# A change to a kernel

A Trainium2 kernel in raw Bass. Each change is traced through the code before it is run; then its result is given, and at the end why.

## The inputs

From the reference program:

~~~python
kernel_name = 'mk_recurrent_d1_jaxref_r4_ee35cf'
_drawn_inputs = setup_inputs
def setup_inputs(seed: int=0):
    np.random.seed(seed)
    _w = jnp.asarray
    def _L0_attn_setup():
        import jax, jax.numpy as jnp
        import numpy as np
        N_HEADS = 16
        ROPE_BASE = 10000.0
        def _rope(x):
            B, L, H, Dh = x.shape
            half = Dh // 2
            inv_freq = 1.0 / ROPE_BASE ** (jnp.arange(0, half, dtype=jnp.float32) / half)
            ang = jnp.arange(L, dtype=jnp.float32)[:, None] * inv_freq[None, :]
            cos = jnp.concatenate([jnp.cos(ang), jnp.cos(ang)], axis=-1).astype(x.dtype)
            sin = jnp.concatenate([jnp.sin(ang), jnp.sin(ang)], axis=-1).astype(x.dtype)
            cos = cos[None, :, None, :]
            sin = sin[None, :, None, :]
            x1, x2 = (x[..., :half], x[..., half:])
            rot = jnp.concatenate([-x2, x1], axis=-1)
            return x * cos + rot * sin
        key = jax.random.key(seed)
        k1, k2, k3 = jax.random.split(key, 3)
        B, L, D = (2, 512, 256)
        x = jax.random.normal(k1, (B, L, D), dtype=jnp.float32)
        w_qkv = jax.random.normal(k2, (3 * D, D), dtype=jnp.float32) * D ** (-0.5)
        w_out = jax.random.normal(k3, (D, D), dtype=jnp.float32) * D ** (-0.5)
        return {'x': x, 'w_qkv': w_qkv, 'w_out': w_out}
    _L0_attn_in = _L0_attn_setup()
    def _L0_ffn_setup():
        import jax, jax.numpy as jnp
        import numpy as np
        B, S, H, E, D = (4, 1024, 256, 8, 64)
        key = jax.random.key(seed)
        k0, k1, k2, k3, k4 = jax.random.split(key, 5)
        scale_h = 1.0 / np.sqrt(H)
        scale_d = 1.0 / np.sqrt(D)
        return {'x': jax.random.normal(k0, (B, S, H), dtype=jnp.float32), 'gate_w': jax.random.normal(k1, (E, H), dtype=jnp.float32) * scale_h, 'wg': jax.random.normal(k2, (E, H, D), dtype=jnp.float32) * scale_h, 'wu': jax.random.normal(k3, (E, H, D), dtype=jnp.float32) * scale_h, 'wd': jax.random.normal(k4, (E, D, H), dtype=jnp.float32) * scale_d}
    _L0_ffn_in = _L0_ffn_setup()
    _d = {'L0_attn_x': _L0_attn_in['x'], 'L0_attn_w_qkv': _L0_attn_in['w_qkv'], 'L0_attn_w_out': _L0_attn_in['w_out'], 'L0_ffn_gate_w': _L0_ffn_in['gate_w'], 'L0_ffn_wg': _L0_ffn_in['wg'], 'L0_ffn_wu': _L0_ffn_in['wu'], 'L0_ffn_wd': _L0_ffn_in['wd']}
    _x0 = _d['L0_attn_x']
    _d['L0_attn_x'] = jax.random.normal(jax.random.fold_in(jax.random.key(seed), 1), (2, 2048, 256), dtype=_x0.dtype)
    del _x0
    return _d
def setup_inputs(seed=0):
    import zlib
    import numpy as np
    out = dict(_drawn_inputs(seed))
    spreads = {}
    factors = {}
    for name, (base, spread) in spreads.items():
        noise = np.random.default_rng([zlib.crc32(name.encode()), seed]).standard_normal(out[name].shape)
        drawn = base * np.exp(spread * noise) if base else spread * noise
        out[name] = jnp.asarray(drawn.astype(out[name].dtype))
    for name, factor in factors.items():
        out[name] = (out[name] * factor).astype(out[name].dtype)
    return out
~~~

## The kernel

This version passes the check below. Parts that the changes do not touch are left out, as marked.

~~~python
import concourse.bass as bass
from concourse import mybir
from contextlib import ExitStack
def layer_kernel(nc, x_in, w_in, wout_in, wg_in, wu_in, wd_in, rope_in, ident_in, rank_in, out):
    F32, BF16, F32R = mybir.dt.float32, mybir.dt.bfloat16, mybir.dt.float32r
    ALU, ACT, AX = mybir.AluOpType, mybir.ActivationFunctionType, mybir.AxisListType
    B, L, D = 2, 2048, 256
    H, DH = 16, 16
    E, DE = 8, 64
    P = 128
    NT = B * L // P
    GT = 4
    NG = NT // GT
    W = GT * P
    KC = D // P
    KB = L // P
# ... lines 17 to 28 left out
    FB = 3
# ... lines 30 to 33 left out
    NPART = 2
    KR = 3 * DH
    KS = KR + NPART
    ABASE = 64
    HM = 2 * KC
    NM = NPART * HM
    NH = B * H
    QT = L // W
    SCALE = DH ** -0.5
    EPS = 1e-5
    NC = B * KC
    NR = 4
    CP = NH // 2 // NC
    LOADS = 6
    CUTS = 4
    NBB = 3
    PVB = 3
    AB = 4
# ... lines 52 to 55 left out
    with ctx:
        def sb(name, shape, dt=F32):
            return ctx.enter_context(nc.sbuf_tensor(name, shape, dt))
        def sem(name):
            return ctx.enter_context(nc.semaphore(name))
        parts_d = nc.dram_tensor("parts_d", (NPART, 2, B * D, L), F32, kind="Internal").ap()
        onum_d = nc.dram_tensor("onum_d", (B * D, L), F32, kind="Internal").ap()
        orec_d = nc.dram_tensor("orec_d", (NH, L), F32, kind="Internal").ap()
        xs_d = nc.dram_tensor("xs_d", (NF * P, D), F32, kind="Internal").ap()
        ys_d = nc.dram_tensor("ys_d", (NF * P, D), F32, kind="Internal").ap()
        x_sb = sb("x_sb", [P, NT, D])
        v_sb = sb("v_sb", [P, NT, D])
        gate = sb("gate", [P, NT, D])
        turn = sb("turn", [P, NT, 2 * DH])
        ident = sb("ident", [P, P])
# ... lines 71 to 76 stand in the diff
        table_in = sb("table_in", [P, 3])
        qs = [sb(f"qs{i}", [P, L]) for i in range(2)]
        ks = [sb(f"ks{i}", [P, L]) for i in range(2)]
        ARENA = 18800
        arena = sb("arena", [P, ARENA])
        at = [0]
        def cut(shape, dt=F32):
# ... lines 84 to 87 left out
            flat = arena[:, at[0]:at[0] + words]
            at[0] += words
            assert at[0] <= ARENA
# ... lines 91 to 96 left out
        w_sb = cut([KC, QK + VG])
        xnT = [cut([KC, W]) for _ in range(2)]
# ... lines 99 to 104 left out
        rope = cut([NT, 3 * DH // 2])
        GROUPS_END = at[0]
        at[0] = 0
        onum = cut([NC, L])
        orec = cut([L])
        HEADS_AT = at[0]
        assert HEADS_AT >= GROUPS_END
        at[0] = 0
        wgu = cut([KC, E, 2 * DE])
        wd2 = cut([E, D])
        xs = [cut([FG, D]) for _ in range(XR)]
        xsT = [cut([KC, P]) for _ in range(2)]
# ... lines 117 to 121 left out
        assert at[0] <= HEADS_AT
        at[0] = HEADS_AT
# ... lines 124 to 126 left out
        mrow = cut([NPART * KB])
        spread = [cut([L // P]) for _ in range(2)]
        wo_sb = cut([KC, D])
        res_at = at[0]
        prob = [cut([L]) for _ in range(2)]
        pst = [prob[i].rearrange("p (m t) -> p m t", m=NM) for i in range(2)]
        after_prob, at[0] = at[0], res_at
        res = [cut([2, D]) for _ in range(NR)]
        assert at[0] <= after_prob
        at[0] = after_prob
        vst = [cut([KB, 32]) for _ in range(2)]
        osb = [cut([W]) for _ in range(2)]
        zeros_at = at[0]
        zeros = cut([ZR, D])
        after_zeros, at[0] = at[0], zeros_at
# ... lines 142 to 148 left out
        assert at[0] <= after_zeros
        at[0] = after_zeros
# ... lines 151 to 161 left out
        ps = ctx.enter_context(nc.psum_tensor("ps", [P, 8, 512], F32))
        def bank_b(i):
            return ps[:, i, :].bitcast(BF16)
        x_loaded = [sem(f"x_loaded{i}") for i in range(len(XCUT) - 1)]
        first_loaded = sem("first_loaded")
# ... lines 167 to 209 left out
        first_ones = sem("first_ones")
# ... lines 211 to 213 left out
        a_loaded = [sem(f"a_loaded{i}") for i in range(2)]
        half_loaded = sem("half_loaded")
        e_scored = sem("e_scored")
        e_reduced = sem("e_reduced")
        a_scored = [sem(f"a_scored{i}") for i in range(2)]
        a_reduced = [sem(f"a_reduced{i}") for i in range(2)]
# ... lines 220 to 227 stand in the diff
        o_stored = [sem(f"o_stored{i}") for i in range(2)]
        spread_in = [sem(f"spread_in{i}") for i in range(2)]
        rec_ready = [sem(f"rec_ready{i}") for i in range(2)]
# ... lines 231 to 245 stand in the diff
        from_one = [*pv_done, *exp_done, *o_out, *o_stored, *a_reduced, *spread_in, *rec_stored]
# ... lines 247 to 257 stand in the diff
            for i, (q_part, k_part) in enumerate(((0, 0), (0, 1), (1, 0))):
                at = base + i * DH
                eng.dma_start(qstack[at:at + DH, cols], parts_d[q_part, 0, rows, cols]).then_inc(done, 16)
                eng.dma_start(kstack[at:at + DH, cols], parts_d[k_part, 1, rows, cols]).then_inc(done, 16)
        @block.sync
        def _(sp):
            for i, (lo, hi) in enumerate(zip(XCUT, XCUT[1:])):
                sp.dma_start(x_sb[:, lo:hi, :], x_v[:, lo:hi, :]).then_inc(x_loaded[i], 16)
# ... lines 266 to 270 left out
            for p in range(NT // 2):
                b, t = divmod(p, KB // 2)
                sp.wait_ge(pt_out, 2 * p + 2)
                for m in range(NPART * 2):
                    a, qk = divmod(m, 2)
                    sp.dma_start(parts_d[a, qk, b * D:(b + 1) * D, t * 2 * P:(t + 1) * 2 * P].rearrange(
                        "(c p) t -> p c t", p=P),
                        pst[p % 2][:, m * KC:(m + 1) * KC, :]).then_inc(parts_stored[p % 2], 16)
                for i in range(2 * p, min(2 * p + 2, NF // ZR)):
                    clear_rows(i)
# ... lines 281 to 287 stand in the diff
                    for i in range(2):
                        sp.wait_ge(parts_stored[i], PSTORES * NT // 8)
                    stack_loads(sp, 0, qs[0], ks[0], ABASE, a_loaded[0], slice(L // 2, L))
                    stack_loads(sp, 0, qs[0], ks[0], 0, loaded[0], slice(L // 2, L))
                if p == NT // 4 + 1:
                    stack_loads(sp, 1, qs[1], ks[1], ABASE, a_loaded[1])
                if p == NT // 4 + 2:
                    stack_loads(sp, 1, qs[1], ks[1], 0, loaded[1])
            def load_a(head, s):
                stack_loads(sp, head, qs[s], ks[s], ABASE, a_loaded[s])
            def load(head, s):
                stack_loads(sp, head, qs[s], ks[s], 0, loaded[s])
            def shift(head, s):
                sp.wait_ge(mrow_ready, head + 1)
# ... lines 302 to 307 stand in the diff
                sp.dma_start(spread[s], osb[s][0:P:32, :]).then_inc(spread_in[s], 16)
                for c in range(QT):
                    sp.dma_start(onum_d[bass.ds(head * DH, DH), c * W:(c + 1) * W],
                                 osb[s][32 * c + 1:32 * c + 1 + DH, :]).then_inc(o_stored[s], 16)
            def store_inverse(head, s, pi):
# ... lines 313 to 318 stand in the diff
                if m:
                    sp.wait_ge(chunk_weighed, m)
                for s in range(2):
                    sp.wait_ge(o_stored[s], past(16 * QT * (m * CP + p1)))
                sp.dma_start(onum[rows, m, :], onum_d[m * P + rows.start:m * P + rows.stop, :]).then_inc(chunk_loaded, 16)
                for s in range(2):
                    sp.wait_ge(rec_stored[s], past(16 * (m * CP + p1)))
                src = orec_d[heads, :].unsqueeze(1).to_broadcast([(p1 - p0) * 2, DH, L])
                sp.dma_start(orec[rows, :], src).then_inc(chunk_loaded, 16)
# ... lines 328 to 341 left out
            def load_experts():
                sp.wait_ge(won_ready, 1)
                for k in range(KC):
                    for i, src in enumerate((wg_in, wu_in)):
                        sp.dma_start(wgu[:, k, :, i * DE:(i + 1) * DE],
                                     src[:, k, :].rearrange("p (e f) -> p e f", f=DE)).then_inc(expert_weights, 16)
# ... lines 348 to 355 left out
            def pair(pi, between=None):
                for s in range(2):
                    n = pi * 2 + s
                    known = isinstance(n, int)
                    if not known or n + 1 < NH:
                        shift(n + 1, 1 - s)
                    if not known or n + 3 < NH:
                        sp.wait_ge(a_scored[1], n * KB + KB)
# ... lines 364 to 374 stand in the diff
            sp.wait_ge(rows_sorted, 16 * NT)
            for g in range(XR):
                load_sorted(g)
            pair(FB - 1, experts)
            for m in range(NC):
                peeled = 2 * (m == NC - 1)
                with sp.Fori(max(m * CP, FB), (m + 1) * CP - peeled) as pi:
                    pair(pi)
                if m == 0:
                    for i in range(XR):
                        sp.wait_ge(y_stored[i], 16 * len(range(i, NF // FG, XR)))
                if not peeled:
                    load_chunk(m, 0, CP)
# ... lines 388 to 394 stand in the diff
        @block.scalar
        def _(act):
            for dst, src in ((ident[:], ident_in), (w_sb, w_in)):
                act.dma_start(dst, src).then_inc(first_loaded, 16)
            for dst, src in ((rope, rope_in), (rank[:], rank_in)):
                act.dma_start(dst, src).then_inc(weights_loaded, 16)
            act.dma_start(wo_sb, wout_in).then_inc(wo_loaded, 16)
            def root(k):
                ts = slice(XCUT[k], XCUT[k + 1])
# ... lines 404 to 416 left out
            def xt_copy(n, i):
# ... lines 418 to 420 left out
                nc.scalar.copy(xnT[n % 2][:, :, i * 2 * P:(i + 1) * 2 * P],
                               ps[:, 4, :].rearrange("p (k t) -> p k t", k=KC)).then_inc(xt_out, 1)
            def qkv_copy(t):
# ... lines 424 to 427 left out
                nc.scalar.copy(qk_s[t % GT], ps[:, o, :])
                nc.scalar.copy(v_sb[:, t:t + 1, :], ps[:, o + 1, 0:D].unsqueeze(1))
                nc.scalar.copy(logits[:, t, :], ps[:, o + 1, D:VG]).then_inc(qkv_out, 1)
            def high_part(t):
# ... lines 432 to 435 left out
                nc.scalar.copy(pst[p % 2][:, 0:HM, half * P:(half + 1) * P].bitcast(F32R),
                               ps[:, 5, :].rearrange("p (m t) -> p m t", m=HM)).then_inc(hi_out, 1)
# ... lines 438 to 459 left out
            def sums_out(s, pi):
                act.wait_ge(pv_done[1], past(pi * KB + (s + 1) * NB2))
                act.wait_ge(spread_in[s], past(pi * 16))
                act.wait_ge(o_stored[s], past(pi * (16 * QT)))
                nc.scalar.copy(osb[s], ps[:, PVB, :]).then_inc(o_out[s], 1)
            def turned_out(i):
# ... lines 466 to 468 left out
                nc.scalar.copy(xsT[i % 2], ps[:, AB, 0:D].rearrange("p (k t) -> p k t", k=KC)).then_inc(xs_out, 1)
            def experts():
                sums_out(1, FB - 1)
                turned_out(0)
                for i in range(NF + 2):
                    if i + 1 < NF:
                        turned_out(i + 1)
                    if i < NF:
# ... lines 477 to 479 left out
                        nc.scalar.activation(hr[i % 2], ps[:, AB + 1 + i % 2, 0:DE], ACT.Relu).then_inc(relu_done, 1)
                    if i >= 2:
# ... lines 482 to 484 left out
                            act.wait_ge(y_stored[g % XR], g // XR * 16)
                        nc.scalar.activation(ysb[g % XR][:, z, :], ps[:, AB + 3, 0:D], ACT.Silu).then_inc(y_out, 1)
                act.wait_ge(xs_out, NF)
                nc.scalar.activation(xsT[0][:, 0, 0:1], xsT[0][:, 0, 0:1], ACT.Exp)
            def exps(pi, s, first):
# ... lines 490 to 496 stand in the diff
                        if isinstance(pi, int) and pi == 0 and s == 0 and kb == 0 and c == 2:
                            act.wait_ge(counts_done, 1)
                            nc.scalar.copy(counts, ps[:, PVB, 0:2 * E]).then_inc(counts_out, 1)
                        if kb == 0 and c == QT - 1 and not first:
                            sums_out(1 - s, pi - 1 + s)
            exps(0, 0, True)
            exps(0, 1, False)
            for pi in range(1, FB):
                for s in range(2):
                    exps(pi, s, False)
# ... lines 507 to 515 stand in the diff
                act.dma_start(out_v[:, 2 * n:2 * n + 2, :], res[n % NR]).then_inc(res_stored[n % NR], 16)
            for i in range(NR):
                act.wait_ge(res_stored[i], 16 * B * ENDT // NR)
        @block.vector
        def _(dve):
            base, count = [0], [0]
            def link(ins, wait=True):
                count[0] += 1
                ins.then_inc(dve_step, 1)
                if wait:
                    dve.wait_ge(dve_step, base[0] + count[0])
            def statistics(lo, hi):
                for t in range(lo, hi):
                    nc.vector.bn_stats(stats[:, t, :], x_sb[:, t, :]).then_inc(stats_done, 1)
            def moments(k):
                ts = slice(XCUT[k], XCUT[k + 1])
                dve.wait_ge(stats_done, ts.stop)
                link(nc.vector.tensor_tensor(mean[:, ts], stats[:, ts, 1], stats[:, ts, 4], ALU.add))
                link(nc.vector.tensor_scalar(mean[:, ts], mean[:, ts], 0.5, None, ALU.mult))
                link(nc.vector.tensor_tensor(tmp[:, 0, ts], stats[:, ts, 1], stats[:, ts, 4], ALU.subtract))
                link(nc.vector.tensor_tensor(tmp[:, 0, ts], tmp[:, 0, ts], tmp[:, 0, ts], ALU.mult))
                link(nc.vector.tensor_tensor(tmp[:, 1, ts], stats[:, ts, 2], stats[:, ts, 5], ALU.add))
                link(nc.vector.tensor_scalar(tmp[:, 1, ts], tmp[:, 1, ts], 1.0 / D, EPS, ALU.mult, ALU.add))
                nc.vector.scalar_tensor_tensor(out=tmp[:, 2, ts], in0=tmp[:, 0, ts], scalar=0.25, in1=tmp[:, 1, ts],
                                               op0=ALU.mult, op1=ALU.add).then_inc(var_ready, 1)
            def inverse(k):
                ts = slice(XCUT[k], XCUT[k + 1])
                dve.wait_ge(std_ready, k + 1)
                link(nc.vector.reciprocal(rstd[:, ts], tmp[:, 3, ts]))
                nc.vector.scalar_tensor_tensor(out=shift_x[:, ts], in0=mean[:, ts], scalar=-1.0, in1=rstd[:, ts],
                                               op0=ALU.mult, op1=ALU.mult).then_inc(norm_ready, 1)
            dve.wait_ge(counters_set, 1)
            nc.vector.memset(table_in[:, 0:1], 0.0).then_inc(table_set, 1)
            for k in range(2):
# ... lines 550 to 553 left out
                if k == 0:
                    for j in range(GT):
                        ins = nc.vector.tensor_scalar(gate[:, j, :], x_sb[:, j, :], mean[:, j:j + 1], rstd[:, j:j + 1],
                                                      ALU.subtract, ALU.mult)
# ... lines 558 to 565 left out
            def rotate(t):
                heads = QK // DH
# ... lines 568 to 570 left out
                full = [P, heads, 2, DH]
                nc.vector.tensor_tensor(rab[t % 2].rearrange("p (h w d) -> p h w d", w=2, d=DH),
                                        qk_s[t % GT].rearrange("p (h o d) -> p h o d", o=1, d=DH).to_broadcast(full),
                                        turn[:, t:t + 1, :].rearrange("p o (w d) -> p o w d", w=2).to_broadcast(full),
                                        ALU.mult).then_inc(rotated, 1)
            def low_part(t):
                dve.wait_ge(hi_out, t + 1)
                p, half = divmod(t, 2)
                here = slice(half * P, (half + 1) * P)
                nc.vector.tensor_tensor(pst[p % 2][:, HM:NM, here].bitcast(F32R),
                                        ps[:, 5, :].rearrange("p (m t) -> p m t", m=HM),
                                        pst[p % 2][:, 0:HM, here], ALU.subtract).then_inc(pt_out, 1)
            def reduce_early(n, t, u):
                dve.wait_ge(e_scored, n + 1)
                nc.vector.tensor_reduce(most[0][:, t, u:u + 1], ps[:, 6:8, :], AX.XY, ALU.max).then_inc(e_reduced, 1)
# ... lines 586 to 609 left out
            def reduce(t, head_slot, tile, u):
                dve.wait_ge(a_scored[u], t + (1 - KB))
                nc.vector.tensor_reduce(most[head_slot][:, tile, u:u + 1], ps[:, AB + 2 * u:AB + 2 + 2 * u, :], AX.XY,
                                        ALU.max).then_inc(a_reduced[u], 1)
            def cut_maxima(k, head, head_slot, slot_before=None, uses=None):
                if k == 0:
                    if isinstance(head, int) and head == 0:
                        dve.wait_ge(e_reduced, NU)
                    else:
                        for u in range(2):
                            dve.wait_ge(a_reduced[u], past(head * KB))
                    link(nc.vector.tensor_reduce(best_m, most[head_slot], AX.X, ALU.max), wait=False)
                else:
                    dve.wait_ge(dve_step, base[0] + count[0])
                if k == 1:
                    link(nc.vector.tensor_copy(mpart[:, 0:KB].bitcast(F32R), best_m), wait=False)
# ... lines 626 to 628 left out
                elif k == 3:
                    if uses is not None:
                        dve.wait_ge(shift_loaded[slot_before], uses)
                    nc.vector.transpose(mrow, mpart).then_inc(mrow_ready, 1)
# ... lines 633 to 637 left out
            def choose():
# ... lines 639 to 644 left out
                nc.vector.tensor_tensor(won, hit, best_l.unsqueeze(2).to_broadcast(full), ALU.is_equal).then_inc(won_ready, 1)
# ... lines 646 to 662 left out
            def experts_of_tiles(k):
                end = ends[(E.bit_length() - 1) % 2][:, E:2 * E - 1]
                by_8 = expert_f.rearrange("p (g z) -> p g z", z=FP)
                if k == 0:
                    route(nc.vector.tensor_tensor(past_end, tile_no.unsqueeze(2).to_broadcast([P, NE, E - 1]),
                                                  end.unsqueeze(1).to_broadcast([P, NE, E - 1]), ALU.is_ge))
                elif k == 1:
                    route(nc.vector.tensor_reduce(expert_f, past_end, AX.X, ALU.add))
                elif k == 2:
                    route(nc.vector.tensor_tensor(by_8, by_8, places.unsqueeze(1).to_broadcast([P, NE // FP, FP]), ALU.mult))
# ... lines 673 to 676 left out
            base[0], count[0] = SETUP_STEPS, 0
# ... lines 678 to 684 left out
            assert count[0] == CUTS - 1
            def invert(s, n):
                dve.wait_ge(spread_in[s], past(n * 16))
                nc.vector.reciprocal(spread[s], spread[s]).then_inc(rec_ready[s], 1)
            def step(pi, last_pair, s, kb):
                g = pi * (2 * KB) + (s * KB + kb)
                ahead = kb + AHEAD - KB
                coming = not (last_pair and s == 1)
                if kb == 1 and s == 0 and isinstance(pi, int) and pi == 0:
                    assign()
                elif kb == 1 and isinstance(pi, int) and pi < FB:
                    experts_of_tiles(pi * 2 + s - 1)
                if kb == 4:
                    invert(1 - s, pi + s)
# ... lines 699 to 704 left out
            def pair(pi, last_pair):
                for s in range(2):
                    for kb in range(KB):
                        step(pi, last_pair, s, kb)
            def experts():
                for i in range(NF + 1):
                    if i < NF:
                        dve.wait_ge(relu_done, i + 1)
                        nc.vector.tensor_tensor(hu[i % 2], hr[i % 2], ps[:, AB + 1 + i % 2, DE:2 * DE], ALU.mult).then_inc(hu_ready, 1)
# ... lines 714 to 718 left out
                        nc.vector.tensor_tensor(inter[i % 2][:, 0:DE], hu[i % 2], hr[i % 2],
                                                ALU.mult).then_inc(inter_ready, 1)
                    if i >= 1:
# ... lines 722 to 724 left out
                        nc.vector.tensor_copy(interT[(i - 1) % 2], ps[:, PVB, 0:P]).then_inc(inter_out, 1)
            for pi in range(FB):
                base[0], count[0] = pi * (2 * (CUTS - 1)) + (SETUP_STEPS + CUTS - 1), 0
                pair(pi, False)
                assert count[0] == 2 * (CUTS - 1)
            experts()
            with dve.Fori(FB, NP - 1) as pi:
                base[0], count[0] = pi * (2 * (CUTS - 1)) + (SETUP_STEPS + CUTS - 1), 0
                pair(pi, False)
# ... lines 734 to 749 stand in the diff
                    if n >= NR:
                        dve.wait_ge(res_stored[n % NR], 16 * (n // NR))
                    link(nc.vector.tensor_tensor(res[n % NR], ps[:, n % 4, :].rearrange("p (t d) -> p t d", d=D),
                                                 gate[:, 2 * n:2 * n + 2, :], ALU.mult))
                    nc.vector.tensor_tensor(res[n % NR], res[n % NR], x_sb[:, 2 * n:2 * n + 2, :],
                                            ALU.add).then_inc(res_ready[n % NR], 1)
        @block.gpsimd
        def _(pool):
# ... lines 758 to 771 left out
            for z in range(FP):
                nc.gpsimd.memset(places[:, z:z + 1], float(E ** z))
            for i in range(2):
                nc.gpsimd.memset(held[i][:, 0:KB, :], 0.0)
            for s in range(2):
                ins = nc.gpsimd.memset(vst[s], 1.0)
# ... lines 778 to 789 stand in the diff
                    pool.wait_ge(pt_done, t - 1)
                turned = rab[t % 2].rearrange("p (h w a d) -> p h w a d", w=2, a=2, d=DH // 2)
                out = rq[t % 2].rearrange("p (h a d) -> p h a d", a=2, d=DH // 2)
                for a in range(2):
                    TT(out[:, :, a, :], turned[:, :, 0, a, :], turned[:, :, 1, 1 - a, :], ALU.add).then_inc(rope_done, 1)
# ... lines 795 to 809 left out
            def place(so_far):
                pool.wait_ge(off_ready, 1)
                full = [P, NT, E]
                step(TT(hit, so_far[:, KB:, :], off.unsqueeze(1).to_broadcast(full), ALU.add))
                step(TT(hit, hit, won, ALU.mult))
                for n in (4, 2):
                    step(TT(hit[:, :, 0:n], hit[:, :, 0:n], hit[:, :, n:2 * n], ALU.add))
                step(TT(pos_f.unsqueeze(2), hit[:, :, 0:1], hit[:, :, 1:2], ALU.add))
# ... lines 818 to 820 left out
            def scatter(lo, hi):
                for t in range(lo, hi):
# ... lines 823 to 826 left out
            def collect(lo, hi):
                if lo == 0:
# ... lines 829 to 831 left out
                for t in range(lo, hi):
# ... lines 833 to 836 left out
            def stage(b, j, s, pi):
                pool.wait_ge(o_out[s], past(pi))
                h = j * 2 + s
                pool.wait_ge(consts_ready, 1)
                nc.gpsimd.tensor_copy(vst[s][:, :, 1:1 + DH],
                                      v_sb[:, b * KB:(b + 1) * KB, bass.ds(h * DH, DH)]).then_inc(v_staged[s], 1)
            def weigh(m):
                pool.wait_ge(chunk_loaded, 16 * 2 * (m + 1))
                nc.gpsimd.tensor_tensor(onum[:, m, :], onum[:, m, :], orec, ALU.mult).then_inc(chunk_weighed, 1)
# ... lines 846 to 863 left out
            for pi in range(2, FB):
                for s in range(2):
                    stage(0, pi, s, pi)
            for s in range(2):
                stage(0, FB, s, FB)
            collect(0, SC)
            stage(0, FB + 1, 0, FB + 1)
            collect(SC, 2 * SC)
            stage(0, FB + 1, 1, FB + 1)
            collect(2 * SC, NT)
            for m in range(1, NC):
                b, first = divmod(m * CP, H // 2)
                skip = max(0, FB + 2 - m * CP)
                with pool.Fori(first + skip, first + CP) as j:
# ... lines 878 to 883 stand in the diff
            pe.wait_ge(first_loaded, 16 * 2)
            def turn_x(n, i):
                pe.wait_ge(xn_ready, n + 1)
                if n or i:
                    pe.wait_ge(xt_out, n * 2 + i)
                for j in range(2 * i, 2 * i + 2):
                    for k in range(KC):
                        last = nc.tensor.transpose(ps[:, 4, (2 * k + j % 2) * P:(2 * k + j % 2 + 1) * P],
                                                   gate[:, n * GT + j, k * P:(k + 1) * P], ident[:])
                last.then_inc(xt_done, 1)
            def qkv(t):
# ... lines 895 to 900 left out
                for k in range(KC):
                    xt = xnT[n % 2][:, k, j * P:(j + 1) * P]
                    nc.tensor.matmul(ps[:, o, :], xt, w_sb[:, k, 0:QK], start=(k == 0), stop=(k == KC - 1))
                    last = nc.tensor.matmul(ps[:, o + 1, 0:VG], xt, w_sb[:, k, QK:QK + VG],
                                            start=(k == 0), stop=(k == KC - 1))
                last.then_inc(qkv_done, 1)
            def turn_q(t):
# ... lines 908 to 910 left out
                for q in range(HM):
                    last = nc.tensor.transpose(ps[:, 5, q * P:(q + 1) * P], rq[t % 2][:, q * P:(q + 1) * P], ident[:])
                last.then_inc(pt_done, 1)
            def score_early(n, t, u):
# ... lines 915 to 921 left out
                for h, base in enumerate((ABASE, 0)):
                    last = nc.tensor.matmul(ps[:, 6 + h, :], qs[0][base:base + KR, t * P:(t + 1) * P].bitcast(F32R),
                                            ks[0][base:base + KR, (2 * u + h) * W:(2 * u + h + 1) * W].bitcast(F32R),
# ... lines 925 to 947 left out
            def score_a(t, head_slot, tile, c):
                u, half = divmod(c, 2)
                if half == 0:
                    pe.wait_ge(a_reduced[u], past(t - KB))
                ins = nc.tensor.matmul(ps[:, AB + c, :], qs[head_slot][ABASE:ABASE + KR, tile * P:(tile + 1) * P].bitcast(F32R),
                                       ks[head_slot][ABASE:ABASE + KR, c * W:(c + 1) * W].bitcast(F32R), start=True, stop=True)
# ... lines 954 to 970 stand in the diff
                                            prob[kb % 2][:, c * W + lo:c * W + hi],
                                            start=(kb == 0 and half == 0), stop=(kb == KB - 1 and half == 1))
                if half:
                    last.then_inc(pv_done[kb % 2], 1)
            pe.wait_ge(pt_out, NT)
# ... lines 976 to 978 left out
            for t in range(KB, AHEAD):
                if t == AHEAD - 1:
                    pe.wait_ge(loaded[0], 16 * LOADS)
                    pe.wait_ge(shift_loaded[0], 64)
                    for c in range(QT - 1):
                        score(0, 0, 0, c)
                for c in range(QT):
                    score_a(t, t // KB, t % KB, c)
            pe.wait_ge(own_ready, 1)
            nc.tensor.matmul(ps[:, PVB, 0:E], before_b[:], own_b, start=True, stop=True)
            nc.tensor.matmul(ps[:, PVB, E:2 * E], ones_b[:], own_b, start=True, stop=True).then_inc(counts_done, 1)
            pe.wait_ge(counts_out, 1)
            score(0, 0, 0, QT - 1)
            def pair(pi, last_pair, hold=False):
                for s in range(2):
                    for kb in range(KB):
                        held_back = hold and s == 1 and kb == KB - 1
                        g = pi * (2 * KB) + (s * KB + kb)
                        ahead = kb + AHEAD - KB
                        with_a = not last_pair or (s == 0 and ahead < KB)
                        with_b = not (last_pair and s == 1 and kb == KB - 1)
                        a_slot = (s + 1 + ahead // KB) % 2
                        b_slot, b_pi = (s, pi) if kb < KB - 1 else (1 - s, pi + s)
                        if with_a and ahead % KB == 0:
# ... lines 1003 to 1009 stand in the diff
                            if with_a:
                                score_a(g + AHEAD, a_slot, ahead % KB, c)
                            if c % 2:
                                weigh_values(pi, s, kb, c // 2)
            def turn_sorted(i):
# ... lines 1015 to 1019 left out
                for k in range(KC):
                    last = nc.tensor.transpose(ps[:, AB, k * P:(k + 1) * P], xs[g % XR][:, z, k * P:(k + 1) * P], ident[:])
                last.then_inc(xs_turned, 1)
            def experts():
# ... lines 1024 to 1026 left out
                for u in range(2):
                    pe.wait_ge(a_reduced[u], past(FB * 2 * KB + AHEAD - KB))
                pe.wait_ge(o_out[1], past(FB))
# ... lines 1030 to 1036 left out
                for i in range(NF + 2):
                    if i + 1 < NF:
                        turn_sorted(i + 1)
                    if i < NF:
# ... lines 1041 to 1045 left out
                        for k in range(KC):
                            last = nc.tensor.matmul(ps[:, AB + 1 + i % 2, 0:2 * DE], xsT[i % 2][:, k, :],
                                                    wgu[:, k, bass.ds(which[i], 1), :], start=(k == 0), stop=(k == KC - 1))
                        last.then_inc(hid_done, 1)
                    if 1 <= i <= NF:
# ... lines 1051 to 1053 left out
                        nc.tensor.transpose(ps[:, PVB, 0:P], inter[(i - 1) % 2], ident[:]).then_inc(inter_turned, 1)
                    if i >= 2:
# ... lines 1056 to 1058 left out
                        nc.tensor.matmul(ps[:, AB + 3, 0:D], interT[(i - 2) % 2], wd2[:, bass.ds(which.pop(i - 2), 1), :],
# ... lines 1060 to 1063 left out
            for pi in range(FB):
                pair(pi, False, hold=(pi == FB - 1))
            experts()
            score(FB, 0, 0, QT - 1)
            for pi in range(FB, NP - 1):
                pair(pi, False)
            pair(NP - 1, True)
            for b in range(B):
                for i in range(ENDT):
                    n = b * ENDT + i
# ... lines 1074 to 1083 stand in the diff
                        pe.wait_ge(res_ready[n % 4], n // 4)
                    for t in range(2):
                        for k in range(KC):
                            last = nc.tensor.matmul(ps[:, i % 4, t * D:(t + 1) * D],
                                                    onum[:, b * KC + k, (2 * i + t) * P:(2 * i + t + 1) * P], wo_sb[:, k, :],
                                                    start=(k == 0), stop=(k == KC - 1))
                    last.then_inc(proj_done, 1)
def kernel(L0_attn_x, L0_attn_w_qkv, L0_attn_w_out, L0_ffn_gate_w, L0_ffn_wg, L0_ffn_wu, L0_ffn_wd):
# ... lines 1092 to 1095 left out
    def rows(a):
# ... lines 1097 to 1103 left out
    arrays = {
        "x": x,
        "w": rows(np.concatenate([np.asarray(L0_attn_w_qkv), np.asarray(L0_ffn_gate_w)], axis=0).T),
        "wout": rows(np.asarray(L0_attn_w_out).T),
        "wg": rows(np.asarray(L0_ffn_wg).transpose(1, 0, 2).reshape(d, e * f)),
        "wu": rows(np.asarray(L0_ffn_wu).transpose(1, 0, 2).reshape(d, e * f)),
        "wd": rows(np.asarray(L0_ffn_wd).reshape(e * f, d)),
        "rope": np.tile(rows(table), (1, x.shape[0], 1)),
        "ident": np.eye(128, dtype=np.float32),
# ... lines 1113 to 1116 left out
    for name, a in arrays.items():
        feed[f"in_{name}"] = a
        args.append(nc.dram_tensor(f"in_{name}", a.shape, mybir.dt.from_np(a.dtype), kind="ExternalInput").ap())
    args.append(nc.dram_tensor("out", x.shape, mybir.dt.float32, kind="ExternalOutput").ap())
# ... lines 1121 to 1123 left out
~~~

## The check

Each version is built for the chip and then run in the instruction-level simulator with its race detector on. The run must end, and the outputs must be finite and agree with the reference within bounds. A version can fail by a data race, a semaphore race, a deadlock, NaN or inf, wrong values, a read of memory that it has not written, or a refusal by the build. The simulator fills memory that was never written with NaN and refuses most reads of bytes that still belong to an earlier tile. The race detector takes semaphore waits and drains, with what follows from them, as order. Queue order serves between TensorE's matmuls and transposes, except in the row-tile case below; on another engine it does not order a compute instruction's write after an earlier compute instruction's read, whatever the distance. It also counts as data races, when nothing orders them, two engines on one PSUM bank and 32-partition quadrant, reads included; two matmuls from different row tiles of one tiling mode into one bank and quadrant; and two Pool instructions in which different Q7 cores both read or both write the same 16 partitions, the cores being counted from each operand's start partition. A wait on an engine's compute instruction covers its earlier compute instructions. Most reads of SBUF or PSUM bytes last written under another tensor's name are refused, padding included.

## Change 1, to the kernel above

~~~diff
--- before.py
+++ after.py
@@ -71,6 +71,7 @@
         before_b = sb("before_b", [P, P], BF16)
         ones_b = sb("ones_b", [P, P], BF16)
         rank = sb("rank", [P, E])
+        sum_rows = sb("sum_rows", [P, P])
         mean = sb("mean", [P, NT])
         rstd = sb("rstd", [P, NT])
         shift_x = sb("shift_x", [P, NT])
@@ -220,8 +221,8 @@
         mrow_ready = sem("mrow_ready")
         shift_loaded = [sem(f"shift_loaded{i}") for i in range(2)]
         loaded = [sem(f"loaded{i}") for i in range(2)]
-        scored = [sem(f"scored{i}") for i in range(NBB)]
-        exp_done = [sem(f"exp_done{i}") for i in range(NBB)]
+        scored = [sem(f"scored{i}") for i in range(8)]
+        exp_done = [sem(f"exp_done{i}") for i in range(8)]
         pv_done = [sem(f"pv_done{i}") for i in range(2)]
         v_staged = [sem(f"v_staged{i}") for i in range(2)]
         o_out = [sem(f"o_out{i}") for i in range(2)]
@@ -231,15 +232,25 @@
         rec_stored = [sem(f"rec_stored{i}") for i in range(2)]
         chunk_loaded = sem("chunk_loaded")
         chunk_weighed = sem("chunk_weighed")
-        normed = sem("normed")
+        last_weighed = sem("last_weighed")
+        last_stored = sem("last_stored")
+        sums_spread = sem("sums_spread")
+        sum_rows_ready = sem("sum_rows_ready")
         proj_done = sem("proj_done")
         res_ready = [sem(f"res_ready{i}") for i in range(NR)]
         res_stored = [sem(f"res_stored{i}") for i in range(NR)]
         PSTORES = 16 * NPART * 2
         NW = 2
         NP = NH // 2
-        BUSES = [[len(range((i - s) % NBB, KB * QT, NBB)) for i in range(NBB)] for s in range(2)]
-        PAIR_BUSES = [BUSES[0][i] + BUSES[1][i] for i in range(NBB)]
+        BENDS = (28,)
+        def banks_of_pair():
+            oldest_first, banks = list(range(NBB)), []
+            for n in range(2 * KB * QT):
+                banks.append(oldest_first.pop(1 if n in BENDS else 0))
+                oldest_first.append(banks[-1])
+            return banks
+        BANKS = banks_of_pair()
+        PAIR_BUSES = [BANKS.count(i) for i in range(NBB)]
         NB2 = KB // 2
         ENDT = KB // 2
         SETUP_STEPS = 7 * (len(XCUT) - 1)
@@ -247,11 +258,20 @@
         counters_set = sem("counters_set")
         def past(n):
             return n + 1
-        def b_bank(s, kb, c):
-            return (kb * QT + c + s) % NBB
+        def place_in_pair(s, kb, c):
+            return (s * KB + kb) * QT + c
+        LAST_BANKS = [(4, 5, 6, 7, 0, 1, 2)[n % 7] for n in range(KB * QT)]
+        def last_head(pi, s):
+            return isinstance(pi, int) and pi == NP - 1 and s == 1
+        def b_bank(pi, s, kb, c):
+            return LAST_BANKS[kb * QT + c] if last_head(pi, s) else BANKS[place_in_pair(s, kb, c)]
         def b_before(pi, s, kb, c):
-            bank = b_bank(s, kb, c)
-            return pi * PAIR_BUSES[bank] + (s * BUSES[0][bank] + (kb * QT + c) // NBB)
+            bank = b_bank(pi, s, kb, c)
+            if last_head(pi, s):
+                pairs, now = (NP - 1) * BANKS.count(bank), BANKS[:KB * QT] + LAST_BANKS[:kb * QT + c]
+            else:
+                pairs, now = pi * PAIR_BUSES[bank], BANKS[:place_in_pair(s, kb, c)]
+            return pairs + now.count(bank)
         block = ctx.enter_context(nc.Block())
         def stack_loads(eng, head, qstack, kstack, base, done, cols=slice(0, L)):
             rows = bass.ds(head * DH, DH)
@@ -281,7 +301,7 @@
                 if p == NT // 8 - 1:
                     for i in range(2):
                         sp.wait_ge(parts_stored[i], PSTORES * NT // 16)
-                    sp.wait_ge(first_ones, 2)
+                    sp.wait_ge(first_ones, 4)
                     for base in (ABASE, 0):
                         stack_loads(sp, 0, qs[0], ks[0], base, half_loaded, slice(0, L // 2))
                 if p == NT // 4 - 1:
@@ -302,6 +322,9 @@
                 for q in range(4):
                     sp.dma_start(qs[s][KR:KS, :].rearrange("a (t q i) -> a t q i", q=4, i=32)[:, :, q, :],
                                  mrow[32 * q:32 * (q + 1), :]).then_inc(shift_loaded[s], 16)
+                    if isinstance(head, int) and head == NH - 1:
+                        sp.dma_start(qs[s][ABASE + KR:ABASE + KS, :].rearrange("a (t q i) -> a t q i", q=4, i=32)[:, :, q, :],
+                                     mrow[32 * q:32 * (q + 1), :]).then_inc(shift_loaded[s], 16)
             def store_sums(head, s, pi):
                 sp.wait_ge(o_out[s], past(pi + 1))
                 sp.wait_ge(rec_stored[s], past(pi * 16))
@@ -313,6 +336,18 @@
                 sp.wait_ge(rec_ready[s], pi + 1 + s)
                 sp.dma_start(orec_d[bass.ds(head, 1), :].rearrange("h (c t) -> (h c) t", t=L // P),
                              spread[s]).then_inc(rec_stored[s], 16)
+            def store_last():
+                sp.wait_ge(last_weighed, 1)
+                for c in range(QT):
+                    sp.dma_start(onum[P - DH:P, NC - 1, c * W:(c + 1) * W],
+                                 osb[1][32 * c + 1:32 * c + 1 + DH, :]).then_inc(last_stored, 16)
+            def load_head(head, s):
+                rows, m = slice(P - 2 * DH, P - DH), NC - 1
+                sp.wait_ge(o_stored[s], past(16 * QT * NP))
+                sp.dma_start(onum[rows, m, :], onum_d[head * DH:(head + 1) * DH, :]).then_inc(chunk_loaded, 16)
+                sp.wait_ge(rec_stored[s], past(16 * NP))
+                src = orec_d[head:head + 1, :].unsqueeze(1).to_broadcast([1, DH, L])
+                sp.dma_start(orec[rows, :], src).then_inc(chunk_loaded, 16)
             def load_chunk(m, p0, p1):
                 rows = slice(p0 * 2 * DH, p1 * 2 * DH)
                 heads = slice((m * CP + p0) * 2, (m * CP + p1) * 2)
@@ -364,11 +399,16 @@
                         load_a(n + 3, 1 - s)
                     if between and s:
                         between()
+                    if known and n == NH - 1:
+                        store_last()
+                        continue
                     store_sums(n, s, pi)
                     if not known or n + 2 < NH:
-                        sp.wait_ge(scored[b_bank(s, KB - 1, QT - 1)], b_before(pi, s, KB - 1, QT - 1) + 1)
+                        sp.wait_ge(scored[b_bank(pi, s, KB - 1, QT - 1)], b_before(pi, s, KB - 1, QT - 1) + 1)
                         load(n + 2, s)
                     store_inverse(n, s, pi)
+                    if known and n == NH - 2:
+                        load_head(n, s)
             for pi in range(FB - 1):
                 pair(pi)
             load_experts()
@@ -388,7 +428,6 @@
             pair(NP - 2)
             load_chunk(NC - 1, 0, CP - 1)
             pair(NP - 1)
-            load_chunk(NC - 1, CP - 1, CP)
             for n in range(1, B * ENDT, 2):
                 sp.wait_ge(res_ready[n % NR], n // NR + 1)
                 sp.dma_start(out_v[:, 2 * n:2 * n + 2, :], res[n % NR]).then_inc(res_stored[n % NR], 16)
@@ -490,7 +529,7 @@
                 for kb in range(KB):
                     act.wait_ge(pv_done[kb % 2], past(pi * KB + (s * NB2 + kb // 2)))
                     for c in range(QT):
-                        bank = b_bank(s, kb, c)
+                        bank = b_bank(pi, s, kb, c)
                         act.wait_ge(scored[bank], b_before(pi, s, kb, c) + 1)
                         nc.scalar.activation(prob[kb % 2][:, c * W:(c + 1) * W], ps[:, bank, :], ACT.Exp,
                                              scale=SCALE).then_inc(exp_done[bank], 1)
@@ -507,9 +546,11 @@
             experts()
             exps(FB, 0, True)
             exps(FB, 1, False)
-            with act.Fori(FB + 1, NP) as pi:
+            with act.Fori(FB + 1, NP - 1) as pi:
                 for s in range(2):
                     exps(pi, s, False)
+            for s in range(2):
+                exps(NP - 1, s, False)
             sums_out(1, NP - 1)
             for n in range(0, B * ENDT, 2):
                 act.wait_ge(res_ready[n % NR], n // NR + 1)
@@ -734,16 +775,14 @@
                 assert count[0] == 2 * (CUTS - 1)
             base[0], count[0] = (NP - 1) * (2 * (CUTS - 1)) + (SETUP_STEPS + CUTS - 1), 0
             pair(NP - 1, True)
-            invert(1, NP)
             base[0], count[0] = base[0] + count[0], 0
+            dve.wait_ge(sums_spread, 1)
+            link(nc.vector.reciprocal(prob[1][:, 0:W], ps[:, AB, :]))
+            dve.wait_ge(o_out[1], past(NP))
+            nc.vector.tensor_tensor(osb[1], osb[1], prob[1][:, 0:W], ALU.mult).then_inc(last_weighed, 1)
             for b in range(B):
                 for i in range(ENDT):
                     n = b * ENDT + i
-                    if n == ENDT // 2:
-                        dve.wait_ge(chunk_loaded, 16 * 2 * (NC + 1))
-                        for t in range(QT):
-                            sl = onum[:, NC - 1, t * W:(t + 1) * W]
-                            nc.vector.tensor_tensor(sl, sl, orec[:, t * W:(t + 1) * W], ALU.mult).then_inc(normed, 1)
                     if n == 0:
                         dve.wait_ge(gate_ready, 16 * NT)
                     dve.wait_ge(proj_done, n + 1)
@@ -778,12 +817,16 @@
             ins.then_inc(consts_ready, 1)
             pool.wait_ge(consts_ready, 1)
             for i in range(2):
-                nc.gpsimd.memset(ks[i][32:64, :], -1.0).then_inc(first_ones, 1)
-            pool.wait_ge(first_ones, 2)
+                for lo in (32, ABASE + 32):
+                    nc.gpsimd.memset(ks[i][lo:lo + 32, :], -1.0).then_inc(first_ones, 1)
+            pool.wait_ge(first_ones, 4)
             pool.wait_ge(weights_loaded, 16 * NW)
             hd = DH // 2
             for lo, src in ((0, 0), (hd, 0), (2 * hd, hd), (3 * hd, 2 * hd)):
                 nc.gpsimd.tensor_copy(turn[:, :, lo:lo + hd], rope[:, :, src:src + hd]).then_inc(turn_ready, 1)
+            pool.wait_ge(first_loaded, 16 * 2)
+            nc.gpsimd.tensor_copy(sum_rows[:].rearrange("p (c i) -> p c i", i=32),
+                                  ident[:, 0:P:32].unsqueeze(2).to_broadcast([P, QT, 32])).then_inc(sum_rows_ready, 1)
             def add_turned(t):
                 pool.wait_ge(rotated, t + 1)
                 if t >= 2:
@@ -878,6 +921,9 @@
                     for s in range(2):
                         stage(b, j, s, j + b * (H // 2))
                 weigh(m - 1)
+            pool.wait_ge(chunk_loaded, 16 * 2 * (NC + 1))
+            nc.gpsimd.tensor_tensor(onum[0:P - DH, NC - 1, :], onum[0:P - DH, NC - 1, :], orec[0:P - DH, :],
+                                    ALU.mult).then_inc(chunk_weighed, 1)
         @block.tensor
         def _(pe):
             pe.wait_ge(counters_set, 1)
@@ -954,17 +1000,20 @@
                 if half:
                     ins.then_inc(a_scored[u], 1)
             def score(pi, s, kb, c):
-                bank = b_bank(s, kb, c)
+                bank = b_bank(pi, s, kb, c)
                 pe.wait_ge(exp_done[bank], past(b_before(pi, s, kb, c)))
-                nc.tensor.matmul(ps[:, bank, :], ks[s][0:KS, kb * P:(kb + 1) * P].bitcast(F32R),
-                                 qs[s][0:KS, c * W:(c + 1) * W].bitcast(F32R), start=True, stop=True).then_inc(scored[bank], 1)
+                if last_head(pi, s) and kb * QT + c < QT:
+                    pe.wait_ge(a_reduced[c // 2], past(NH * KB - KB))
+                at = ABASE if last_head(pi, s) and c % 2 else 0
+                nc.tensor.matmul(ps[:, bank, :], ks[s][at:at + KS, kb * P:(kb + 1) * P].bitcast(F32R),
+                                 qs[s][at:at + KS, c * W:(c + 1) * W].bitcast(F32R), start=True, stop=True).then_inc(scored[bank], 1)
             def weigh_values(pi, s, kb, half):
                 if kb == 0 and half == 0:
                     pe.wait_ge(v_staged[s], pi + 1)
                     pe.wait_ge(o_out[1 - s], past(pi + s))
                 if half == 0:
                     for c in range(1, QT):
-                        pe.wait_ge(exp_done[b_bank(s, kb, c)], past(b_before(pi, s, kb, c) + 1))
+                        pe.wait_ge(exp_done[b_bank(pi, s, kb, c)], past(b_before(pi, s, kb, c) + 1))
                 lo, hi = half * W // 2, (half + 1) * W // 2
                 for c in range(QT):
                     last = nc.tensor.matmul(ps[32 * c:32 * (c + 1), PVB, lo:hi], vst[s][:, kb, :],
@@ -1003,7 +1052,7 @@
                             pe.wait_ge(a_loaded[a_slot], (pi + 2) * (16 * LOADS))
                         if with_b and kb == KB - 1:
                             pe.wait_ge(loaded[b_slot], (pi + 1 + s) * (16 * LOADS))
-                            pe.wait_ge(shift_loaded[b_slot], (pi + 1 + s) * 64)
+                            pe.wait_ge(shift_loaded[b_slot], (pi + 1 + s) * 64 + 64 * last_head(b_pi, b_slot))
                         for c in range(QT):
                             if with_b and not (held_back and c == QT - 1):
                                 score(b_pi, b_slot, (kb + 1) % KB, c)
@@ -1074,10 +1123,14 @@
                     if n == 0:
                         pe.wait_ge(wo_loaded, 16)
                     if i == 0:
-                        pe.wait_ge(chunk_weighed, min(KC * (b + 1), NC - 1))
-                        pe.wait_ge(a_reduced[0], past(NH * KB - KB))
-                    if b == B - 1:
-                        pe.wait_ge(normed, i // 2 + 1)
+                        pe.wait_ge(chunk_weighed, KC * (b + 1))
+                    if b == B - 1 and i == 0:
+                        pe.wait_ge(last_stored, 16 * QT)
+                    if n == 1:
+                        pe.wait_ge(o_out[1], past(NP))
+                        pe.wait_ge(sum_rows_ready, 1)
+                        pe.wait_ge(exp_done[AB], past(LAST_BANKS.count(AB)))
+                        nc.tensor.matmul(ps[:, AB, :], sum_rows[:], osb[1], start=True, stop=True).then_inc(sums_spread, 1)
                     if n == PVB:
                         pe.wait_ge(o_out[1], past(NP))
                     if n >= 4:
~~~

### Trace

1. Hunks in diff order.
- New SBUF tensor `sum_rows` [P,P], 512 bytes per partition.
- `scored` and `exp_done` grow from 3 to 8 each. `normed` goes; `last_weighed`, `last_stored`, `sums_spread` and `sum_rows_ready` come.
- `BUSES` is replaced by `BANKS`, with one bend at n=28, and `LAST_BANKS` gives head 31 banks 4,5,6,7,0,1,2.
- The `first_ones` wait rises from 2 to 4. `shift` sends four more DMAs into qs[1] rows 112-113 for head 31.
- `store_last` and `load_head` replace the last `load_chunk`.
- ACT peels pair NP-1.
- DVE normalises head 31 in `osb[1]`; `invert(1, NP)` and the `normed` multiplies go.
- Pool: memsets of ks rows 96-127, a build of `sum_rows`, a multiply of `onum[0:112]`.
- PE: row base 0 or 64 for head 31, new waits, and a sums matmul into bank 4.

2. Space. x_sb, v_sb and gate take 3×32768 = 98304; turn 4096; ident 512; before_b and ones_b 512; rank 32; mean, rstd and shift_x 384; table_in 12; qs and ks 32768; arena 75200. That is 211820, and sum_rows makes 212332. The Trainium skill's SBUF page gives about 208 KiB usable, 212992 bytes. A few hundred bytes remain, enough for padding; any tensors in left-out lines 151-161 cannot be added.

3. Does the bend break bank counting? Tiles 0-27 use n%3. At n=28 the list is [1,2,0], `pop(1)` gives 2, leaving [1,0,2]; then 1,0,2 repeats. Place 63 is bank 0 (34%3=1), 126 is bank 0, 127 is bank 2. `b_before` counts uses in `BANKS[:place]` plus pi*`PAIR_BUSES`, so PE, ACT and SP derive the same numbers from one function. SP's `scored[b_bank(pi, s, KB - 1, QT - 1)]` wait is the last score's own count. Consistent.

4. Can the shorter reuse distance deadlock? Tile 28 = (kb 7, c 0) needs the exp of tile 26 = (6,2). At a pair start, tile 128 in bank 0 needs 126, 129 in bank 1 needs 125, 130 in bank 2 needs 127. Those exps need only `pv_done` of two kb earlier, already issued on PE. With `hold`, pair FB-1 issues (FB,0,0,0..2), needing tiles 126, 125 and 127, which ACT runs before `experts()`. The c=3 tile needs an exp after the experts and is the one held back. No cycle.

5. Head 31's banks. Score(15,1,0,c) uses bank 4+c; `exp_done` there starts at one through `from_one`, and past(0)=1 lets it in. The bank may still hold A scores being reduced: `pe.wait_ge(a_reduced[c // 2], past(NH * KB - KB))` is 497, one initial plus 496 reductions, with u=0 for banks 4,5 and u=1 for 6,7. At n=4, bank 0 waits for all of head 30's uses, since `now` includes `BANKS[:64]`. ACT's `exps(NP - 1, ...)` passes an integer and picks the same banks.

6. Two row tiles in one bank? n=0 goes to bank 4 from rows 0-49, n=7 to bank 4 from rows 64-113. The second waits on the first's exp, which waited on `scored[4]`; ordered. Adjacent n differ in bank. The old `score_a` writes from row 64 are separated by `a_reduced`.

7. Contents at base 64. `load_a(31, 1)` comes at n=28 and nothing replaces it; n=29 onward fails n+3<NH. PE waited `a_loaded` before `score_a` of head 31. The triples match the base-0 copy. ks rows 112-113 hold -1 from the memset of 96-127; loads overwrite only 96-111 there, after SP's `first_ones` wait of 4. qs rows 112-113 get the shift: head 31's shift is in the integer pair(15), s=0. Slot 1 totals 16*64+64=1088; PE waits (15+1+0)*64+64=1088. No unwritten read.

8. ACT and PV at the end. `weigh_values` waits for exp c=1..3 on their own banks; c=0 is an earlier ACT instruction. `sums_out(1, 15)` needs `pv_done[1]` 15*16+16+1=257, the exact total, and `o_stored[1]` past 960, heads up to 29. No wait remains on a head 31 `o_stored`, `spread_in` or `rec_ready`, because SP does `continue` before `store_sums` and `store_inverse`, and the last `load_chunk` and `invert(1, NP)` are gone.

9. Head 30. `invert(0, 16)` at kb 4 of s=1 still raises `rec_ready[0]` to 16, which `store_inverse` awaits. `load_head` writes onum rows 96-111 from onum_d rows 480-495 and orec from head 30, after 1025 on `o_stored[0]` and 257 on `rec_stored[0]`. orec's previous reader is covered by the `chunk_weighed` wait of 3 in `load_chunk(3, 0, 3)`. chunk_loaded totals ten DMAs, 160; Pool waits 16*2*5=160. Rows 0-95 came from that load_chunk, so all 112 rows are written. Pool's two inputs and output are SBUF at partition 0, legal. `chunk_weighed` becomes 4 and PE's waits are 2 and 4.

10. The sums matmul. `sum_rows[k, 32c+i] = ident[k, 32c]`, so output row m is osb row 32*(m//32), the sum for column block c, because vst column 0 is one. Pool waits `first_loaded` 32 before reading ident. Before this matmul PE waits `o_out[1]` 17 = 1+16, `sum_rows_ready`, and `exp_done[4]` 1+10=11 (n=0,7,...,63: ten uses). Every osb row is finite, as vst's unused columns are ones.

11. DVE waits `sums_spread`, so PE has finished reading osb[1] and all PV reads of prob[1]. Does the reciprocal into prob[1] overlap `res`? `res` takes 4*512=2048 words from `res_at`, exactly prob[0]; prob[1] is outside. `link` orders the reciprocal before the multiply, and its one PSUM input is allowed. The `o_out` wait and ACT's waits on head 29's stores cover osb[1].

12. Does the early DVE wait cycle with PE? PE does projection 0 into bank 0 and the sums matmul without waiting on DVE; the first `res_ready` wait is n=4. Bank 0's exps finished: kb 15's `weigh_values` waits covered tiles 61-63. Bank 3 is guarded by `o_out`. The DVE read of bank 4 meets no later PE write there.

13. `store_last` waits `last_weighed`, then moves osb rows 32c+1..32c+16 to onum rows 112-127, columns c*W: four DMAs, 64. PE waits 64 at n=8, before its first read of chunk 3. Pool writes rows 0-111 only, so they are disjoint. SP's result stores follow and DVE needs none before n=4, so nothing circles.

14. Weighing it: every changed count matches and each new buffer has an ordered writer. The riskiest new access is head 31's alternating row tiles in banks 4-7, closed by `pe.wait_ge(exp_done[bank], past(b_before(pi, s, kb, c)))` with the `a_reduced` wait. Residual risk is the SBUF margin and unseen uses of the changed names. The forecast is a pass.

Verdict before the run: it passes the check (chance of passing: 84 in 100).

### Result

The version passed the check. It also gave the right result on a Trainium2 chip.

## Why change 1 passed

A near version failed with a data race:

~~~text
RaceCondition: Single-core race (core 0)
READ(ident) without proper synchronization with prior op WRITE(ident) that updates first_loaded to 16, but this READ only waited on first_loaded >= 0. The prior op is SDMA packets on HWDGE queue of Activation (qActDynamicHW) engines 0,1,2,3,4,5,6,7,8,9,10,11,12,13,14,15 (#0 on engine 0).
Prior Instruction I-1197 : ACT DMACopy out=[dt.float32@ident_set:[[128, 128], [1, 128]]] in=[dt.float32@in_ident_set:[[128, 128], [1, 128]]] queue=qActDynamicHW mode=Copy oob_is_err=True cce_op=AluOpType.bypass single_packet=False ant_dge_precooked=True  update:S[first_loaded]+=16
[cut]
~~~

From that version to this one:

~~~diff
--- before.py
+++ after.py
@@ -821,10 +821,11 @@
                     nc.gpsimd.memset(ks[i][lo:lo + 32, :], -1.0).then_inc(first_ones, 1)
             pool.wait_ge(first_ones, 4)
-            nc.gpsimd.tensor_copy(sum_rows[:].rearrange("p (c i) -> p c i", i=32),
-                                  ident[:, 0:P:32].unsqueeze(2).to_broadcast([P, QT, 32])).then_inc(sum_rows_ready, 1)
             pool.wait_ge(weights_loaded, 16 * NW)
             hd = DH // 2
             for lo, src in ((0, 0), (hd, 0), (2 * hd, hd), (3 * hd, 2 * hd)):
                 nc.gpsimd.tensor_copy(turn[:, :, lo:lo + hd], rope[:, :, src:src + hd]).then_inc(turn_ready, 1)
+            pool.wait_ge(first_loaded, 16 * 2)
+            nc.gpsimd.tensor_copy(sum_rows[:].rearrange("p (c i) -> p c i", i=32),
+                                  ident[:, 0:P:32].unsqueeze(2).to_broadcast([P, QT, 32])).then_inc(sum_rows_ready, 1)
             def add_turned(t):
                 pool.wait_ge(rotated, t + 1)
~~~

The easiest place to break is the new Pool read of `ident`. ACT loads it by DMA: `act.dma_start(dst, src).then_inc(first_loaded, 16)` runs twice, for `ident` and `w_sb`. Pool read neither in the printed older lines, and PE's own `pe.wait_ge(first_loaded, 16 * 2)` orders PE, not Pool.

The passing version puts `pool.wait_ge(first_loaded, 16 * 2)` before the `tensor_copy` into `sum_rows`. Two DMAs share the semaphore, so only the full 32 proves that `ident` has landed. The DMA page of the Trainium skill says that a DMA's data is known to be there only once the full increment has arrived, and that placing two DMAs on one queue is not a substitute for waiting on the first one's completion.

The near version made that copy after `pool.wait_ge(first_ones, 4)`, which covers Pool's own memsets. Its message gives the WRITE of `ident` by the ACT DMA I-1197 and a READ that "only waited on first_loaded >= 0". The reading instruction is cut off; likely it is this copy, since the edit moves only it and adds only that wait. The copy now stands after `weights_loaded` too: that semaphore counts `rope` and `rank`.

The consumer is ordered too: PE issues `pe.wait_ge(sum_rows_ready, 1)` before the matmul that reads `sum_rows`.

The trace in hindsight. Step 10 decided it for the near version's fault: "Pool waits `first_loaded` 32 before reading ident". Step 14 ranked the alternating row tiles as riskier; that suspicion was closed by its own waits in steps 5 and 6.

Step 4 has one false phrase: "Those exps need only `pv_done` of two kb earlier". Each exp also waits `act.wait_ge(scored[bank], b_before(pi, s, kb, c) + 1)`. Those scores stand earlier on PE, so the absence of a cycle still holds.

Recounted and right: a few hundred bytes left from the printed tensors, 497 on `a_reduced`, 1088 on `shift_loaded[1]`, 160 on `chunk_loaded`, 11 on `exp_done[AB]`.

Step 2 rested on left-out tensors; the pass settles that everything fits. Step 14's doubt about unseen uses of changed names is settled as well.

To carry over. When a change makes an engine read a DMA-loaded buffer that other engines already use, check that this engine's own waits before the read prove the load complete: for instance a wait for the full count of the DMAs issued so far on the load's semaphore, or for another engine's increment made after such a wait.
